# A change to a kernel

A Trainium2 kernel in raw Bass. Each change is traced through the code before it is run; then its result is given, and at the end why.

## The inputs

The reference program's inputs, by name, type and shape:

~~~text
x: float32 [8, 512, 1024]
ctx_2048: float32 [8, 512, 1024]
g_xattn: float32 [1]
g_ffn: float32 [1]
L0_xattn_ssm_kernel: float32 [64, 1024]
L0_xattn_D: float32 [64]
L0_ffn_G: float32 [1024, 8]
L0_ffn_gate_w: float32 [8, 128, 1024]
L0_ffn_up_w: float32 [8, 128, 1024]
L0_ffn_down_w: float32 [8, 1024, 128]
L0_ffn_lora_A: float32 [8, 16, 1024]
L0_ffn_lora_B: float32 [8, 1024, 16]
~~~

## The kernel

This version passes the check below. Parts that the changes do not touch are left out, as marked.

~~~python
from contextlib import ExitStack
import concourse.bass as bass
from concourse import mybir
F32 = mybir.dt.float32
F32R = mybir.dt.float32r
ALU = mybir.AluOpType
ACT = mybir.ActivationFunctionType
AX = mybir.AxisListType
P = 128
B, CH, L = 8, 512, 1024
HD = 8
NH = CH // HD
HT = 2
CT = HT * HD
NT = CH // CT
NC = L // P
IB = HD * B
WR = IB + IB // 2
ND = 4
YC = ND * IB + IB // 2
# ... lines 21 to 30 left out
HALF = 512
E, F, R = 8, 128, 16
# ... lines 33 to 35 left out
WQ = E * WC // NT
BQ = R * L // P * E // NT
WT = WQ + BQ
TOKENS = NT * P
GT = 4
LANDED = 32 * NT // E
SLOTS = 2 * TOKENS // P + E - 1
SG = SLOTS + 1
# ... lines 44 to 55 stand in the diff
    eng.wait_ge(routed.split, done + 1)
    V.tensor_scalar(routed.row_i[:, :, part], routed.block_i[:, :, part], P - 1, None, ALU.bitwise_and).then_inc(routed.split, 1)
    eng.wait_ge(routed.split, done + 2)
    V.tensor_scalar(routed.block_i[:, :, part], routed.block_i[:, :, part], P.bit_length() - 1, None,
                    ALU.logical_shift_right).then_inc(routed.split, 1)
# ... lines 61 to 72 stand in the diff
    def __init__(self, nc, ctx, g_xattn, g_ffn, ident, order, utri, ones, iota, grid, number):
        sb = lambda n, s: ctx.enter_context(nc.sbuf_tensor("const_" + n, s, F32))
        self.g_xattn, self.g_ffn = sb("g_xattn", [P, 1]), sb("g_ffn", [P, 1])
        self.ident, self.utri, self.ones = sb("ident", [P, P]), sb("utri", [P, P]), sb("ones", [P, P])
        self.order = sb("order", [P, E])
        self.iota = sb("iota", [P, P])
        self.grid = sb("grid", [P, SG])
        self.number = sb("number", [P, NT + 1])
        self.first = [(self.ident, ident), (self.g_xattn, g_xattn), (self.g_ffn, g_ffn)]
        self.later = [(self.order, order), (self.utri, utri), (self.ones, ones), (self.iota, iota),
                      (self.grid, grid), (self.number, number)]
class Chosen:
    def __init__(self, nc, ctx):
        sb = lambda n, s, dt=F32: ctx.enter_context(nc.sbuf_tensor(n, s, dt))
# ... lines 87 to 95 left out
class Weights:
    def __init__(self, nc, ctx):
        sb = lambda n, s, dt=F32: ctx.enter_context(nc.sbuf_tensor(n, s, dt))
        self.lb = ctx.enter_context(nc.sbuf_tensor("lora_b", [P, 2, L], F32R))
# ... lines 100 to 104 left out
        sb = lambda n, s, dt=F32: ctx.enter_context(nc.sbuf_tensor(n, s, dt))
# ... lines 106 to 108 left out
        part = bass.AP(tensor=w_d.tensor, offset=w_d.offset + NT // E * e * P * WT + WQ,
                       ap=[[WT, P], [P * WT, NT // E], [1, BQ]])
# ... lines 111 to 115 left out
    def load(self, eng, whi_d, wlo_d, e, singly=False):
# ... lines 117 to 129 left out
        eng.indirect_dma_start(out=self.buffer[k % NB][:], out_offset=None, in_=normed_d,
                               in_offset=bass.IndirectOffsetOnAxis(ap=keep.token[:, k:k + 1], axis=0)) \
            .then_inc(self.landed[k % NB], 16)
class Routed:
    def __init__(self, nc, ctx):
        sb = lambda n, s, dt=F32: ctx.enter_context(nc.sbuf_tensor(n, s, dt))
        I32 = mybir.dt.int32
        self.early, self.late = slice(0, TE), slice(TE, NT)
        self.rows_hi = [sb(f"kvhi{h}", [P, NC, YC], F32R) for h in range(HT)]
        self.rows_lo = [sb(f"kvlo{h}", [P, NC, YC], F32R) for h in range(HT)]
        self.scores, self.weight = sb("scores", [P, NT, E]), sb("weight", [P, NT, 2 * E])
        self.one_hot = sb("one_hot", [P, 2, NT, E])
        self.chosen, self.sums = sb("chosen", [P, NT, E], F32R), sb("sums", [P, E], F32R)
        self.place = sb("place", [P, 2, NT])
        self.row_i, self.block_i = sb("row_i", [P, 2, NT], I32), sb("block_i", [P, 2, NT], I32)
        self.row, self.block = sb("row_f", [P, 2, NT]), sb("block_f", [P, 2, NT])
        self.both = sb("utri_ones", [P, 2 * P], F32R)
        self.utri, self.ones = self.both[:, 0:P], self.both[:, P:2 * P]
        self.before = sb("before", [P, E, E])
# ... lines 149 to 163 stand in the diff
        sb = lambda n, s, dt=F32: ctx.enter_context(nc.sbuf_tensor(n, s, dt))
        sem = lambda n: ctx.enter_context(nc.semaphore(n))
        x_nat = [sb(f"x_nat{p}", [P, L]) for p in range(2)]
        x_new = [sb(f"x_new{p}", [P, L]) for p in range(2)]
        xn = sb("xn", [P, L])
        cT = [sb(f"cT{p}", [P, HT, NC, WR]) for p in range(2)]
        qT = [sb(f"qT{p}", [P, HT, NC, WR]) for p in range(2)]
# ... lines 171 to 182 left out
        ident, gate = constants.ident, constants.g_xattn
# ... lines 184 to 195 left out
        dcol = sb("dcol", [NH, 1])
        gt = sb("gt", [P, 1])
        epsc = sb("epsc", [P, 1])
# ... lines 199 to 210 left out
        Y = [ctx.enter_context(nc.psum_tensor(f"Y{s}", [P, 2, HALF], F32)) for s in range(2)]
        OP = ctx.enter_context(nc.psum_tensor("OP", [P, L], F32))
# ... lines 213 to 223 stand in the diff
        k_sum = sem("k_sum")
        khi_done, klo_done = sem("khi_done"), sem("klo_done")
# ... lines 226 to 238 left out
        shared_ready, common_done = sem("shared_ready"), sem("common_done")
        joined = sem("joined")
        y_ready = sem("y_ready")
        z_done = sem("z_done")
# ... lines 243 to 262 left out
        xt_ready = sem("xt_ready")
        q_done = sem("q_done")
        es = sem("early_step")
        early_exp, early_counted = sem("early_exp"), sem("early_counted")
        sums_ready = sem("sums_ready")
# ... lines 268 to 274 stand in the diff
        stored = [lambda i: 8 * i, lambda i: 8 * i - 8]
        with nc.Block() as block:
            @block.sync
            def _(eng):
                eng.dma_start(krow, k_d).then_inc(k_in, 16)
                eng.dma_start(dcol[:], dskip_d).then_inc(k_in, 16)
# ... lines 281 to 305 left out
                def body(i, p, first=False, last=False):
                    if not first and not last:
                        eng.wait_ge(kv_done, 4 * i)
                        eng.dma_start(cT[1 - p][:], c_d[i + 1]).then_inc(c_in[1 - p], 16)
                    if not first:
                        eng.wait_ge(res_done, i)
                    if not last:
                        eng.dma_start(x_nat[1 - p][:], x_d[i + 1]).then_inc(x_in[1 - p], 16)
                    if not first:
                        eng.dma_start(out_d[i - 1], x_new[1 - p][:]).then_inc(x_out[1 - p], 16)
                    if not last:
                        eng.wait_ge(y_ready, 8 * i + 4)
                        windows(2 * i + 2, 0)
                    if not first:
                        eng.wait_ge(n2_done, i)
                        eng.dma_start(normed_d[i - 1, :, 0:L], n2[1 - p][:]).then_inc(n2_out[1 - p], 16)
                    eng.wait_ge(wlo_done, i + 1)
                    if not last:
                        eng.dma_start(w_raw[:], w_d[i + 1]).then_inc(w_in, 16)
                    eng.dma_start(whi_d[i], w_hi[:].bitcast(F32)).then_inc(w_out, 16)
                    eng.dma_start(wlo_d[i], w_lo[:].bitcast(F32)).then_inc(w_out, 16)
                    if not last:
                        eng.wait_ge(y_ready, 8 * i + 8)
                        windows(2 * i + 3, 1)
# ... lines 330 to 351 left out
            def _(eng):
# ... lines 353 to 380 left out
                def low_difference(n, h):
                    eng.wait_ge(diffhi_done, n + 1)
                    nc.gpsimd.tensor_tensor(diff_lo[h][:], diff[:], diff_hi[h][:].bitcast(F32),
                                            ALU.subtract).then_inc(difflo_done[h], 1)
                def low_w(i):
                    eng.wait_ge(whi_done, i + 1)
                    nc.gpsimd.tensor_tensor(w_lo[:], w_raw[:], w_hi[:].bitcast(F32), ALU.subtract).then_inc(wlo_done, 1)
# ... lines 388 to 395 left out
                def route_early():
# ... lines 397 to 411 stand in the diff
                    if not last:
                        head(i + 1, 1 - p, 0, 16 * (k + 1 + p))
                body(0, 0, 0)
# ... lines 415 to 422 left out
            def _(eng):
                def squares(n, p, h):
# ... lines 425 to 505 left out
                def take_small(i):
# ... lines 507 to 511 left out
                    nc.scalar.copy(gated[0:2 * E, :], XP[0:2 * E, 0:2 * P]).then_inc(small_done, 1)
                eng.wait_ge(k_sum, 1)
                nc.scalar.copy(krow_hi, krow).then_inc(khi_done, 1)
                eng.wait_ge(ks_sum, 1)
                nc.scalar.copy(ksum_hi, ksum).then_inc(kshi_done, 1)
                eng.wait_ge(const_in, 64)
                nc.scalar.activation(gt[:], gate[:], ACT.Tanh).then_inc(gate_ready, 1)
                nc.scalar.activation(routed.gate[:], constants.g_ffn[:], ACT.Tanh).then_inc(routed.gate_done, 1)
                nc.scalar.copy(ag_parts[:, :, 0, :], ag[:]).then_inc(ag_split, 1)
                root(0, 0, 16)
# ... lines 522 to 529 stand in the diff
                    high_w(i)
                    if not first:
                        normalize2(i - 1, 1 - p)
                    if not (isinstance(i, int) and i < 2):
                        take_small(i - 2)
                    if not last:
# ... lines 536 to 543 stand in the diff
                        high_n2(i - 1)
# ... lines 545 to 560 stand in the diff
                high_n2(NT - 1)
# ... lines 562 to 568 stand in the diff
                def multiply(i, p, h, n):
                    s, r = n % 2, ORDER[n]
                    idx = 8 * i + 4 * h + n
                    eng.wait_ge(y_ready, idx + 1)
# ... lines 573 to 577 left out
                    if n in (1, 2):
                        eng.wait_ge(common_done, 2 * i + h + 1)
                        nc.vector.tensor_tensor(y, y, common[h][:], (ALU.add, ALU.subtract)[n - 1]).then_inc(joined, 1)
# ... lines 581 to 620 left out
                def take_lr(i):
                    eng.wait_ge(turned, i + 1)
                    at = slice(i, i + 1) if isinstance(i, int) else bass.ds(i, 1)
                    to = logits[:, at, :].rearrange("p o n -> p (o n)")
                    nc.vector.tensor_reduce(to, view(XP[:], [[1, E], [P, 2], [E, 2]], HALF), AX.XY, ALU.add).then_inc(lr_done, 1)
# ... lines 626 to 642 left out
                nc.vector.tensor_tensor(ag_parts[:, :, 1, :], ag[:], ag_parts[:, :, 0, :].bitcast(F32), ALU.subtract).then_inc(ag_split, 1)
                n = [0]
                V = nc.vector
                def link(ins, name=None):
                    n[0] += 1
                    step_at[name] = n[0]
                    ins.then_inc(es, 1)
                    eng.wait_ge(es, n[0])
# ... lines 651 to 687 stand in the diff
                    total(i, p, 0, 0)
                    if not first:
                        residual(i - 1, 1 - p)
                    multiply(i, p, 0, 1)
                    total(i, p, 0, 1)
                    if not first:
                        invert2(i - 1)
                    multiply(i, p, 0, 2)
                    total(i, p, 0, 2)
                    multiply(i, p, 0, 3)
                    total(i, p, 0, 3)
                    if not (isinstance(i, int) and i < 2):
                        take_lr(i - 2)
                    if not last:
# ... lines 702 to 737 stand in the diff
                    w = slice(d * P, (d + 1) * P)
# ... lines 739 to 741 left out
                def shared(i, h):
# ... lines 743 to 748 left out
                    for a in range(2):
                        for c in range(2):
                            mm = block(OP[:, a * HALF:a * HALF + YC], t_hi[h], t_lo[h], 4 + a - c, diff_hi[h], diff_lo[h], c,
# ... lines 752 to 775 left out
                def transpose_x(i):
# ... lines 777 to 781 left out
                    for c in range(NC):
                        mm = nc.tensor.transpose(XP[:, c * P:(c + 1) * P], xn[:, c * P:(c + 1) * P], ident[:])
                    mm.then_inc(xt_ready, 1)
                def transpose_o(i, p):
                    eng.wait_ge(sum_done, 8 * i + 8)
                    eng.wait_ge(common_done, min(2 * i + 3, 2 * NT) if isinstance(i, int) else 2 * i + 3)
                    for c in range(NC):
                        mm = nc.tensor.transpose(OP[:, c * P:(c + 1) * P], oT[p][:, c, :], ident[:])
                    mm.then_inc(o_ready, 1)
                def transpose_n2(i, p):
# ... lines 792 to 796 left out
                    for c in range(NC):
                        mm = nc.tensor.transpose(XP[:, c * P:(c + 1) * P], n2[p][:, c * P:(c + 1) * P], ident[:])
                    mm.then_inc(n2t_ready, 1)
                def project(i):
                    eng.wait_ge(n2lo_done, i + 1)
                    eng.wait_ge(q_done, min(i + 3, NT) if isinstance(i, int) else i + 3)
                    for c in range(NC):
                        mm = nc.tensor.matmul(XP[0:2 * E, 0:2 * P], ag_parts[:, c].rearrange("p o n -> p (o n)"),
                                              n2_parts[:, c].rearrange("p o n -> p (o n)"), start=c == 0, stop=c == NC - 1)
                    mm.then_inc(ag_ready, 1)
                def turn(i):
                    eng.wait_ge(small_done, i + 1)
                    for half in range(2):
                        mm = nc.tensor.transpose(XP[:, HALF + half * P:HALF + (half + 1) * P],
                                                 gated[:, half * P:(half + 1) * P], ident[:])
# ... lines 812 to 818 stand in the diff
                        transpose_o(i - 1, 1 - p)
                    conv(i, 0, 1)
                    conv(i, 0, 2)
                    if not (isinstance(i, int) and i < 2):
                        project(i - 2)
                    conv(i, 0, 3)
                    shared(i, 1)
                    if not (isinstance(i, int) and i < 2):
                        turn(i - 2)
                    conv(i, 1, 0)
                    if not first:
                        transpose_n2(i - 1, 1 - p)
                    conv(i, 1, 1)
                    conv(i, 1, 2)
                    if not last:
                        transpose_x(i + 1)
                    conv(i, 1, 3)
# ... lines 836 to 867 stand in the diff
def route_tokens(nc, ctx, keep, routed, weights, rows, logits, constants, normed_d, whi_d, wlo_d, bhi_d, blo_d, weight_d, spare_d):
    sb = lambda n, s, dt=F32: ctx.enter_context(nc.sbuf_tensor(n, s, dt))
    sem = lambda n: ctx.enter_context(nc.semaphore(n))
    ps = lambda n, s: ctx.enter_context(nc.psum_tensor(n, s, F32))
    I32 = mybir.dt.int32
    order, iota, grid, number = constants.order, constants.iota, constants.grid, constants.number
    early, late = routed.early, routed.late
    sc, one_hot = routed.scores[:, late], routed.one_hot
    ta, tb = sb("ta", [P, TL, E]), sb("tb", [P, TL, E])
    chosen = sb("late_chosen", [P, TL, E], F32R)
    col, top = sb("col", [P, TL]), [sb(f"top{c}", [P, TL]) for c in range(2)]
    nt, end = sb("nt", [P, E]), sb("end", [P, E])
    begin = sb("begin", [P, E])
# ... lines 881 to 890 stand in the diff
    need_i = sb("need_i", [P, NB, SG], I32)
    CNT, IDX = ps("CNT", [P, HALF]), ps("IDX", [P, HALF])
    UNUSED = ps("UNUSED", [P, HALF])
    TOT = CNT[:, TL * E:(TL + 1) * E]
    weighted = sem("late_weighted")
# ... lines 896 to 900 left out
    token_done = sem("token_done")
# ... lines 902 to 911 stand in the diff
        def link(ins, name=None):
            n[0] += 1
            at[name] = n[0]
            ins.then_inc(rt, 1)
            eng.wait_ge(rt, n[0])
        def tokens(c):
# ... lines 918 to 923 stand in the diff
        eng.wait_ge(ex_done, 1)
        link(V.tensor_reduce(col[:], sc, AX.X, ALU.add))
        link(V.reciprocal(col[:], col[:]))
        link(V.tensor_tensor(sc, sc, tokens(col[:]), ALU.mult))
        for c, left in enumerate((sc, ta[:])):
            oh = one_hot[:, c, late]
# ... lines 930 to 937 left out
        link(V.tensor_tensor(chosen[:], one_hot[:, 0, late], one_hot[:, 1, late], ALU.add), "chosen")
# ... lines 939 to 942 left out
        link(V.tensor_scalar(nti[:], TOT, float(P - 1), float(P), ALU.add, ALU.max))
        link(V.tensor_scalar(nti[:], nti[:], P.bit_length() - 1, None, ALU.logical_shift_right))
        link(V.tensor_copy(nt[:], nti[:]))
# ... lines 946 to 965 stand in the diff
        link(V.tensor_reduce(expert[:], ended[:], AX.X, ALU.add))
# ... lines 967 to 973 left out
        V.tensor_scalar(keep.token[:], IDX[:, 0:SG], -1.0, 0.0, ALU.add, ALU.max).then_inc(token_done, 1)
        link(V.tensor_scalar(spare[:], IDX[:, 0:SG], 0.0, number[:, NT:NT + 1], ALU.is_equal, ALU.mult))
        V.scalar_tensor_tensor(out=keep.dest[:], in0=IDX[:, 0:SG], scalar=-1.0, in1=spare[:], op0=ALU.add,
                               op1=ALU.add)
# ... lines 978 to 986 left out
    def route_sync(eng):
# ... lines 988 to 990 left out
        eng.wait_ge(weighted, 1)
        eng.dma_start(weight_d[:, late], routed.weight[:, late]).then_inc(routed.weight_out, 16)
# ... lines 993 to 999 left out
        eng.wait_ge(keep.tables_done, 1)
# ... lines 1001 to 1027 stand in the diff
        eng.wait_ge(token_done, 1)
        for k in range(NB):
            rows.gather(eng, keep, normed_d, k)
            if k == 1:
                nc.gpsimd.memset(issued[:], 0.0).then_inc(first_rows, 1)
    def route_tensor(eng):
        def idle(count):
# ... lines 1035 to 1063 stand in the diff
    sem = lambda n: ctx.enter_context(nc.semaphore(n))
    ps = lambda n, s: ctx.enter_context(nc.psum_tensor(n, s, F32))
    ident = constants.ident
# ... lines 1067 to 1075 left out
    XT = ps("XU", [P, L])
    GU = [ps(f"GU{p}", [P, HALF]) for p in range(2)]
    D = [ps(f"DD{c}", [P, HALF]) for c in range(2)]
    xt_ready, xhi_done, xlo_done = sem("xt_ready3"), sem("xhi_done3"), sem("xlo_done3")
# ... lines 1080 to 1124 left out
        def slot(k, q, first=False, last=False):
# ... lines 1126 to 1146 left out
        slot(0, 0, first=True)
# ... lines 1148 to 1176 left out
        def slot(k, q, first=False, last=False):
# ... lines 1178 to 1193 left out
        slot(0, 0, first=True)
# ... lines 1195 to 1256 left out
        def slot(k, q, first=False, last=False):
# ... lines 1258 to 1273 left out
        slot(0, 0, first=True)
# ... lines 1275 to 1291 left out
        logits = ctx.enter_context(nc.sbuf_tensor("logits", [P, NT, E], F32))
        constants = Constants(nc, ctx, g1, g2, ident, order, utri, ones, iota, grid, number)
        routed, weights = Routed(nc, ctx), Weights(nc, ctx)
        by_token = normed.rearrange("t p l -> (t p) l")
        weight = by_token.rearrange("(t p) l -> p t l", p=P)[:, :, L:RW]
# ... lines 1297 to 1300 left out
        keep, rows = Chosen(nc, ctx), Rows(nc, ctx)
# ... lines 1302 to 1360 left out
    ins = [nc.dram_tensor("in_" + n, v.shape, mybir.dt.from_np(v.dtype), kind="ExternalInput").ap() for n, v in arrays.items()]
# ... lines 1362 to 1366 left out
~~~

## The check

Each version is built for the chip and then run in the instruction-level simulator with its race detector on. The run must end, and the outputs must be finite and agree with the reference within bounds. A version can fail by a data race, a semaphore race, a deadlock, NaN or inf, wrong values, a read of memory that it has not written, or a refusal by the build. The simulator fills memory that was never written with NaN and refuses most reads of bytes that still belong to an earlier tile. The race detector takes semaphore waits and drains, with what follows from them, as order. Queue order serves between TensorE's matmuls and transposes, except in the row-tile case below; on another engine it does not order a compute instruction's write after an earlier compute instruction's read, whatever the distance. It also counts as data races, when nothing orders them, two engines on one PSUM bank and 32-partition quadrant, reads included; two matmuls from different row tiles of one tiling mode into one bank and quadrant; and two Pool instructions in which different Q7 cores both read or both write the same 16 partitions, the cores being counted from each operand's start partition. A wait on an engine's compute instruction covers its earlier compute instructions. Most reads of SBUF or PSUM bytes last written under another tensor's name are refused, padding included.

## Change 1, to the kernel above

~~~diff
--- before.py
+++ after.py
@@ -44,12 +44,12 @@
 RW = L + 2 * E
 NB = 4
 BACK = SLOTS // NB
-TE = NT - 3
+TE = 22
+TG = -(-TE // GT)
 TL = NT - TE
 def keep_busy(nc, out, weights, moving, count):
     for _ in range(count):
         nc.tensor.matmul(out, weights, moving, start=True, stop=True)
-FIRST_ROWS = ((1, 0), (0, 1))
 def split_places(nc, eng, routed, part, done):
     V = nc.vector
     V.tensor_copy(routed.block_i[:, :, part], routed.place[:, :, part]).then_inc(routed.split, 1)
@@ -61,12 +61,24 @@
     V.tensor_copy(routed.row[:, :, part], routed.row_i[:, :, part]).then_inc(routed.cast, 1)
     eng.wait_ge(routed.split, done + 3)
     V.tensor_copy(routed.block[:, :, part], routed.block_i[:, :, part]).then_inc(routed.blocks, 1)
-def number_rows(engine, routed, constants, c, half, within):
-    tiles = [t for t in range(half * NT // 2, (half + 1) * NT // 2) if within.start <= t < within.stop]
-    for t in tiles:
+ROWS = [(c, t) for c in range(2) for t in range(TE)]
+LATE = [(c, t) for c in range(2) for t in range(TE, NT)]
+ACT_ROWS, DVE_ROWS = ROWS[:28], ROWS[28:]
+ACT_LATE, DVE_LATE, POOL_LATE = LATE[:8], LATE[8:16], LATE[16:]
+def number_rows(engine, routed, constants, rows, done):
+    for c, t in rows:
         ins = engine.tensor_scalar(routed.numbered(c, t), constants.iota[:], routed.row[:, c, t:t + 1],
                                    constants.number[:, t:t + 1], ALU.is_equal, ALU.mult)
-    ins.then_inc(routed.rows_done[c][half], 1)
+    ins.then_inc(done, 1)
+def square_rows(nc, routed, constants, squares, rows, done):
+    for n, (c, t) in enumerate(rows):
+        ins = nc.scalar.activation(squares[:, n, :], constants.iota[:], ACT.Square, bias=routed.row[:, c, t:t + 1], scale=-1.0)
+    ins.then_inc(done, 1)
+def clip_rows(nc, routed, constants, squares, rows, done):
+    for n, (c, t) in enumerate(rows):
+        ins = nc.scalar.activation(routed.numbered(c, t), squares[:, n, :], ACT.Relu, bias=constants.number[:, t:t + 1],
+                                   scale=-2.0 * TOKENS)
+    ins.then_inc(done, 1)
 def view(ap, dims, shift=0):
     return bass.AP(tensor=ap.tensor, offset=ap.offset + shift, ap=[list(ap.ap[0])] + [list(d) for d in dims])
 class Constants:
@@ -149,15 +161,16 @@
         self.gate = sb("gt2", [P, 1])
         sem = lambda n: ctx.enter_context(nc.semaphore(n))
         self.gate_done = sem("gate2_done")
-        self.rows_done = [[sem(f"rows_done{c}{half}") for half in range(2)] for c in range(2)]
+        self.rows_act, self.rows_dve, self.rows_pool = sem("rows_act"), sem("rows_dve"), sem("rows_pool")
         self.placed = sem("placed")
         self.cleared = sem("cleared")
         self.cast, self.split, self.blocks = sem("cast"), sem("split"), sem("blocks")
         self.weight_out = sem("weight_out")
     def numbered(self, c, t):
-        half, at = t // (NT // 2), t % (NT // 2)
-        rows = (self.rows_hi, self.rows_lo)[half][c][:].rearrange("p c y -> p (c y)")
-        return rows[:, at * P:(at + 1) * P]
+        n = c * TE + t if t < TE else 2 * TE + c * TL + t - TE
+        held = NC * YC // P
+        tensor = (self.rows_hi[0], self.rows_lo[0], self.rows_hi[1], self.rows_lo[1])[n // held]
+        return tensor[:].rearrange("p c y -> p (c y)")[:, n % held * P:(n % held + 1) * P]
 def attend(nc, logits, constants, routed, weights, weight_d, bhi_d, blo_d, x_d, c_d, k_d, dskip_d, ag_d, w_d, khi_d, klo_d, kshi_d, kslo_d, out_d, normed_d, whi_d, wlo_d):
     ctx = ExitStack()
     with ctx:
@@ -213,11 +226,11 @@
         XP = ctx.enter_context(nc.psum_tensor("XP", [P, L], F32))
         shared_y = view(OP[:], [[HALF, 2], [1, YC]])
         early, late = routed.early, routed.late
-        free = qT[0][:].rearrange("p h c w -> p (h c w)")
-        left, mark, product = [free[:, n * TE * E:(n + 1) * TE * E].rearrange("p (t e) -> p t e", e=E) for n in range(3)]
-        ranked = free[:, 3 * TE * E:5 * TE * E].rearrange("p (c t e) -> p c t e", c=2, e=E)
-        best = routed.place[:, 0, early]
-        CNT = Y[0][:, 0, 0:NT * E]
+        left, mark, product = [sb(n, [P, TE, E]) for n in ("left", "mark", "product")]
+        ranked = sb("early_ranked", [P, 2, TE, E])
+        best = sb("best", [P, TE])
+        apart = xn[:].rearrange("p (n r) -> p n r", r=P)
+        CNT = Y[0][:, 0, YC:YC + TG * GT * E]
         later_in = sem("later_in")
         const_in = sem("const_in")
         k_in = sem("k_in")
@@ -268,7 +281,8 @@
         weighted, weight_zero = sem("weighted"), sem("weight_zero")
         less_done, sums_done = sem("less_done"), sem("sums_done")
         chosen_zero, product_done = sem("chosen_zero"), sem("product_done")
-        groups = sb("groups", [P, NT // GT, E], F32R)
+        groups = sb("groups", [P, TG, E], F32R)
+        row_squares = sem("row_squares")
         step_at = {}
         def kernel_window(d, n, row, width):
             return bass.AP(tensor=d.tensor, offset=n * row, ap=[[1, P], [1, width]])
@@ -397,15 +411,12 @@
                     eng.wait_ge(routed.gate_done, 1)
                     nc.gpsimd.memset(weights.lb[:].bitcast(F32), 0.0).then_inc(weights.lb_zero, 1)
                     nc.gpsimd.memset(routed.weight[:, late], 0.0).then_inc(routed.cleared, 1)
-                    nc.gpsimd.memset(routed.chosen[:, late].bitcast(F32), 0.0).then_inc(chosen_zero, 1)
                     eng.wait_ge(sums_done, 1)
                     nc.gpsimd.tensor_tensor(product[:], routed.scores[:, early], routed.chosen[:, early].bitcast(F32),
                                             ALU.mult).then_inc(product_done, 1)
-                    eng.wait_ge(routed.cast, 1)
-                    for c, half in FIRST_ROWS:
-                        number_rows(nc.gpsimd, routed, constants, c, half, early)
                 head(0, 0, 0, 16)
                 nc.gpsimd.memset(routed.weight[:, early], 0.0).then_inc(weight_zero, 1)
+                nc.gpsimd.memset(routed.chosen[:, TE:TG * GT].bitcast(F32), 0.0).then_inc(chosen_zero, 1)
                 def body(i, p, k, last=False):
                     head(i, p, 1, 16 * (k + 1))
                     low_w(i)
@@ -522,8 +533,11 @@
                 normalize(0, 0)
                 head(0, 0, 0)
                 take_q(0, 0)
-                def body(i, p, k, first=False, last=False):
+                def body(i, p, k, first=False, last=False, weigh=False):
                     take_common(2 * i, 0)
+                    if weigh:
+                        eng.wait_ge(less_done, 1)
+                        nc.scalar.activation(routed.scores[:, early], routed.scores[:, early], ACT.Exp).then_inc(early_exp, 1)
                     head(2 * i + 1, p, 1)
                     if not first:
                         root2(i - 1, 1 - p)
@@ -536,8 +550,12 @@
                         root(i + 1, 1 - p, 16 * (k + 1 + p))
                     take_common(2 * i + 1, 1)
                     if last:
-                        eng.wait_ge(less_done, 1)
-                        nc.scalar.activation(routed.scores[:, early], routed.scores[:, early], ACT.Exp).then_inc(early_exp, 1)
+                        eng.wait_ge(routed.cast, 1)
+                        eng.wait_ge(xt_ready, NT)
+                        square_rows(nc, routed, constants, apart, ACT_ROWS[:4], row_squares)
+                        eng.wait_ge(y_ready, 8 * NT - 4)
+                        eng.wait_ge(row_squares, 1)
+                        clip_rows(nc, routed, constants, apart, ACT_ROWS[:4], routed.rows_act)
                     if not last:
                         head(2 * i + 2, 1 - p, 0)
                     if not first:
@@ -545,16 +563,27 @@
                     if not last:
                         normalize(i + 1, 1 - p)
                         take_q(i + 1, 1 - p)
+                eng.wait_ge(later_in, 16 * len(constants.later))
+                nc.scalar.copy(routed.utri, constants.utri[:]).then_inc(sums_ready, 1)
+                nc.scalar.copy(routed.ones, constants.ones[:]).then_inc(sums_ready, 1)
                 body(0, 0, 0, first=True)
                 body(1, 1, 0)
-                with eng.Fori(1, NT // 2 - 1) as k:
+                with eng.Fori(1, NT // 2 - 4) as k:
                     for p in range(2):
                         body(2 * k + p, p, k)
+                body(NT - 8, 0, NT // 2 - 4)
+                body(NT - 7, 1, NT // 2 - 4, weigh=True)
+                body(NT - 6, 0, NT // 2 - 3)
+                body(NT - 5, 1, NT // 2 - 3)
+                body(NT - 4, 0, NT // 2 - 2)
+                body(NT - 3, 1, NT // 2 - 2)
                 body(NT - 2, 0, NT // 2 - 1)
                 body(NT - 1, 1, NT // 2 - 1, last=True)
-                nc.scalar.copy(routed.utri, constants.utri[:]).then_inc(sums_ready, 1)
-                nc.scalar.copy(routed.ones, constants.ones[:]).then_inc(sums_ready, 1)
-                nc.scalar.activation(dcol[:], epsc[0:NH, :], ACT.Sqrt)
+                for n in range(3):
+                    rows = ACT_ROWS[4 + 8 * n:12 + 8 * n]
+                    square_rows(nc, routed, constants, apart, rows, row_squares)
+                    eng.wait_ge(row_squares, n + 2)
+                    clip_rows(nc, routed, constants, apart, rows, routed.rows_act)
                 take_small(NT - 2)
                 root2(NT - 1, 1)
                 normalize2(NT - 1, 1)
@@ -562,7 +591,7 @@
                 nc.scalar.activation(dcol[:], epsc[0:NH, :], ACT.Exp)
                 eng.wait_ge(weight_zero, 1)
                 eng.wait_ge(product_done, 1)
-                nc.scalar.mul(routed.weight[:, early, 0:E], product, routed.gate[:, 0:1]).then_inc(weighted, 1)
+                nc.scalar.mul(routed.weight[:, early, 0:E], product[:], routed.gate[:, 0:1]).then_inc(weighted, 1)
                 take_small(NT - 1)
             @block.vector
             def _(eng):
@@ -651,37 +680,45 @@
                 def tokens(c):
                     return c.rearrange("p (t o) -> p t o", o=1).to_broadcast([P, TE, E])
                 sc = routed.scores[:, early]
-                def start_early():
-                    link(V.tensor_reduce(best, logits[:, early], AX.X, ALU.max))
-                    V.tensor_tensor(sc, logits[:, early], tokens(best), ALU.subtract).then_inc(less_done, 1)
-                def scale_early():
+                def less_than_best():
+                    link(V.tensor_reduce(best[:], logits[:, early], AX.X, ALU.max))
+                    V.tensor_tensor(sc, logits[:, early], tokens(best[:]), ALU.subtract).then_inc(less_done, 1)
+                def scale():
                     eng.wait_ge(early_exp, 1)
-                    link(V.tensor_reduce(best, sc, AX.X, ALU.add))
-                    link(V.reciprocal(best, best))
-                    link(V.tensor_tensor(sc, sc, tokens(best), ALU.mult))
-                def choose_early(c):
-                    src, oh = (sc, left)[c], routed.one_hot[:, c, early]
-                    link(V.tensor_reduce(best, src, AX.X, ALU.max))
-                    link(V.tensor_tensor(mark, src, tokens(best), ALU.is_equal))
-                    link(V.tensor_tensor(mark, mark, constants.order[:].rearrange("p (o e) -> p o e", o=1)
+                    link(V.tensor_reduce(best[:], sc, AX.X, ALU.add))
+                    link(V.reciprocal(best[:], best[:]))
+                    link(V.tensor_tensor(sc, sc, tokens(best[:]), ALU.mult))
+                def choose(c):
+                    src, oh = (sc, left[:])[c], routed.one_hot[:, c, early]
+                    link(V.tensor_reduce(best[:], src, AX.X, ALU.max))
+                    link(V.tensor_tensor(mark[:], src, tokens(best[:]), ALU.is_equal))
+                    link(V.tensor_tensor(mark[:], mark[:], constants.order[:].rearrange("p (o e) -> p o e", o=1)
                                          .to_broadcast([P, TE, E]), ALU.mult))
-                    link(V.tensor_reduce(best, mark, AX.X, ALU.max))
-                    link(V.tensor_tensor(oh, mark, tokens(best), ALU.is_equal))
-                    if c == 0:
-                        link(V.scalar_tensor_tensor(out=left, in0=oh, scalar=-2.0, in1=sc, op0=ALU.mult, op1=ALU.add))
-                def count_early():
+                    link(V.tensor_reduce(best[:], mark[:], AX.X, ALU.max))
+                    link(V.tensor_tensor(oh, mark[:], tokens(best[:]), ALU.is_equal))
+                def choose_first():
+                    choose(0)
+                    link(V.scalar_tensor_tensor(out=left[:], in0=routed.one_hot[:, 0, early], scalar=-2.0, in1=sc,
+                                                op0=ALU.mult, op1=ALU.add))
+                def choose_second():
+                    choose(1)
+                def count():
                     link(V.tensor_tensor(routed.chosen[:, early], routed.one_hot[:, 0, early], routed.one_hot[:, 1, early], ALU.add))
                     eng.wait_ge(chosen_zero, 1)
                     with nc.allow_low_precision("counts up to 32 are exact"):
-                        link(V.tensor_reduce(groups[:], routed.chosen[:].bitcast(F32).rearrange("p (g t) e -> p g e t", t=GT), AX.X, ALU.add), "chosen")
+                        link(V.tensor_reduce(groups[:], routed.chosen[:, 0:TG * GT].bitcast(F32).rearrange("p (g t) e -> p g e t", t=GT), AX.X, ALU.add), "chosen")
                         V.tensor_reduce(routed.sums[:], groups[:].bitcast(F32).rearrange("p g e -> p e g"), AX.X, ALU.add).then_inc(sums_done, 1)
-                def place_early():
+                def rank():
                     eng.wait_ge(early_counted, 1)
-                    link(V.tensor_tensor(ranked, routed.one_hot[:, :, early],
+                    link(V.tensor_tensor(ranked[:], routed.one_hot[:, :, early],
                                          CNT[:, 0:TE * E].rearrange("p (o t e) -> p o t e", o=1, e=E).to_broadcast([P, 2, TE, E]), ALU.mult))
-                    link(V.tensor_reduce(routed.place[:, :, early], ranked, AX.X, ALU.add))
+                    link(V.tensor_reduce(routed.place[:, :, early], ranked[:], AX.X, ALU.add))
+                def place():
                     split_places(nc, eng, routed, early, 0)
-                def body(i, p, k, first=False, last=False, starts=False):
+                    link(V.tensor_tensor(routed.before[:], constants.iota[:, 0:E].rearrange("p (o e) -> p o e", o=1).to_broadcast([P, E, E]),
+                                         constants.iota[:, 0:E].rearrange("p (e o) -> p e o", o=1).to_broadcast([P, E, E]),
+                                         ALU.is_lt))
+                def body(i, p, k, first=False, last=False, route=None):
                     if not first:
                         total(i - 1, 1 - p, 1, 3)
                     multiply(i, p, 0, 0)
@@ -702,36 +739,38 @@
                         invert(i + 1)
                     multiply(i, p, 1, 0)
                     total(i, p, 1, 0)
-                    if starts:
-                        start_early()
                     if not first:
                         low_n2(i - 1)
                     multiply(i, p, 1, 1)
                     total(i, p, 1, 1)
+                    if route is not None:
+                        route()
                     multiply(i, p, 1, 2)
                     total(i, p, 1, 2)
                     multiply(i, p, 1, 3)
                 body(0, 0, 0, first=True)
                 body(1, 1, 0)
-                with eng.Fori(1, NT // 2 - 1) as k:
+                with eng.Fori(1, NT // 2 - 4) as k:
                     for p in range(2):
                         body(2 * k + p, p, k)
-                body(NT - 2, 0, NT // 2 - 1, starts=True)
+                eng.wait_ge(later_in, 16 * len(constants.later))
+                body(NT - 8, 0, NT // 2 - 4, route=less_than_best)
+                body(NT - 7, 1, NT // 2 - 4, route=scale)
+                body(NT - 6, 0, NT // 2 - 3, route=choose_first)
+                body(NT - 5, 1, NT // 2 - 3, route=choose_second)
+                body(NT - 4, 0, NT // 2 - 2, route=count)
+                body(NT - 3, 1, NT // 2 - 2, route=rank)
+                body(NT - 2, 0, NT // 2 - 1, route=place)
                 body(NT - 1, 1, NT // 2 - 1, last=True)
                 total(NT - 1, 1, 1, 3)
-                scale_early()
+                number_rows(nc.vector, routed, constants, DVE_ROWS[:4], routed.rows_dve)
                 residual(NT - 1, 1)
-                choose_early(0)
+                take_lr(NT - 2)
+                number_rows(nc.vector, routed, constants, DVE_ROWS[4:9], routed.rows_dve)
                 invert2(NT - 1)
-                choose_early(1)
-                count_early()
-                take_lr(NT - 2)
+                number_rows(nc.vector, routed, constants, DVE_ROWS[9:], routed.rows_dve)
                 low_n2(NT - 1)
-                place_early()
                 take_lr(NT - 1)
-                link(V.tensor_tensor(routed.before[:], constants.iota[:, 0:E].rearrange("p (o e) -> p o e", o=1).to_broadcast([P, E, E]),
-                                     constants.iota[:, 0:E].rearrange("p (e o) -> p e o", o=1).to_broadcast([P, E, E]),
-                                     ALU.is_lt))
             @block.tensor
             def _(eng):
                 def block(out, w_hi, w_lo, d, m_hi, m_lo, c, start=False, stop=False):
@@ -812,7 +851,22 @@
                     mm.then_inc(turned, 1)
                 eng.wait_ge(const_in, 64)
                 transpose_x(0)
-                def body(i, p, first=False, last=False):
+                def count():
+                    eng.wait_ge(sums_ready, 2)
+                    eng.wait_ge(es, step_at["chosen"])
+                    by_group = routed.chosen[:, 0:TG * GT].rearrange("p (g t) e -> p g t e", t=GT)
+                    nc.tensor.matmul(CNT, routed.utri, routed.chosen[:, 0:TG * GT].rearrange("p t e -> p (t e)"), start=True, stop=False)
+                    grouped = CNT.rearrange("p (g t e) -> p g t e", t=GT, e=E)
+                    for s in range(1, GT):
+                        nc.tensor.matmul(grouped[:, :, s:GT, :], routed.ones, by_group[:, :, 0:GT - s, :], start=False, stop=False)
+                    for s in range(1, TG):
+                        mm = nc.tensor.matmul(grouped[:, s:TG], routed.ones,
+                                              groups[:, 0:TG - s, :].rearrange("p g (o e) -> p g o e", o=1)
+                                              .to_broadcast([P, TG - s, GT, E]), start=False, stop=s == TG - 1)
+                    mm.then_inc(early_counted, 1)
+                def body(i, p, first=False, last=False, counts=False):
+                    if counts:
+                        count()
                     shared(i, 0)
                     conv(i, 0, 0)
                     if not first:
@@ -836,32 +890,23 @@
                 body(0, 0, first=True)
                 eng.wait_ge(ag_split, 2)
                 body(1, 1)
-                with eng.Fori(1, NT // 2 - 1) as k:
+                with eng.Fori(1, NT // 2 - 2) as k:
                     for p in range(2):
                         body(2 * k + p, p)
+                body(NT - 4, 0)
+                body(NT - 3, 1, counts=True)
                 body(NT - 2, 0)
                 body(NT - 1, 1, last=True)
                 eng.wait_ge(z_done, 8 * NT - 1)
                 def idle(count):
                     keep_busy(nc, Y[0][:, 1, 0:2 * P], t_hi[0][:, 0:P], t_hi[0][:, 0:2 * P], count)
-                idle(40)
+                idle(33)
                 transpose_o(NT - 1, 1)
                 project(NT - 2)
                 turn(NT - 2)
-                idle(30)
+                idle(26)
                 transpose_n2(NT - 1, 1)
-                eng.wait_ge(sums_ready, 2)
-                eng.wait_ge(es, step_at["chosen"])
-                nc.tensor.matmul(CNT, routed.utri, routed.chosen[:].rearrange("p t e -> p (t e)"), start=True, stop=False)
-                grouped = CNT.rearrange("p (g t e) -> p g t e", t=GT, e=E)
-                by_group = routed.chosen[:].rearrange("p (g t) e -> p g t e", t=GT)
-                for s in range(1, GT):
-                    nc.tensor.matmul(grouped[:, :, s:GT, :], routed.ones, by_group[:, :, 0:GT - s, :], start=False, stop=False)
-                for s in range(1, NT // GT):
-                    mm = nc.tensor.matmul(grouped[:, s:NT // GT], routed.ones,
-                                          groups[:, 0:NT // GT - s, :].rearrange("p g (o e) -> p g o e", o=1)
-                                          .to_broadcast([P, NT // GT - s, GT, E]), start=False, stop=s == NT // GT - 1)
-                mm.then_inc(early_counted, 1)
+                idle(16)
                 project(NT - 1)
                 idle(3)
                 turn(NT - 1)
@@ -881,10 +926,10 @@
     nti = sb("nti", [P, E], I32)
     sums = sb("late_sums", [P, E, E])
     ranked = sb("ranked", [P, 2, TL, E])
-    opening = sb("opening", [P, 2 * NT, E])
+    opening = [sb("opening", [P, 2, TE, E]), sb("late_opening", [P, 2, TL, E])]
     slot = sb("slot_f", [P, 2, NT])
     is_slot = sb("is_slot", [P, 2, NT, SG], F32R)
-    squares = sb("squares", [P, NT // 2, P])
+    squares = sb("squares", [P, len(ACT_LATE), P])
     ended = sb("ended", [P, SG, E])
     expert, spare = sb("expert", [P, SG]), sb("spare", [P, SG])
     began, last, shift = sb("began", [P, SG]), sb("last", [P, SG]), sb("shift", [P, NB, SG])
@@ -902,10 +947,10 @@
     idx_done = sem("idx_done")
     squared = sem("squared")
     begin_done = sem("begin_done")
-    slots_done = [[sem(f"slots_done{c}{half}") for half in range(2)] for c in range(2)]
+    slots_done = sem("slots_done")
     spare_out = keep.spare_out
     at = {}
-    PIECES = (1, 0), (0, 1), (1, 1), (0, 0)
+    PIECES = (0, slice(0, 8)), (0, slice(8, TE)), (1, slice(0, TE))
     def route_vector(eng):
         n = [0]
         V = nc.vector
@@ -918,6 +963,16 @@
             return c.rearrange("p (t o) -> p t o", o=1).to_broadcast([P, TL, E])
         def experts(c):
             return c.rearrange("p (o e) -> p o e", o=1).to_broadcast([P, TL, E])
+        def open_slots(part, n, have):
+            link(V.tensor_tensor(opening[n][:], one_hot[:, :, part],
+                                 begin[:].rearrange("p (c t e) -> p c t e", c=1, t=1).to_broadcast([P, 2, part.stop - part.start, E]), ALU.mult))
+            link(V.tensor_reduce(slot[:, :, part], opening[n][:], AX.X, ALU.add))
+            eng.wait_ge(routed.blocks, have)
+            link(V.tensor_tensor(slot[:, :, part], slot[:, :, part], routed.block[:, :, part], ALU.add))
+        def compare(c, part):
+            dims = [P, part.stop - part.start, SG]
+            return V.tensor_tensor(is_slot[:, c, part], slot[:, c, part].rearrange("p (t o) -> p t o", o=1).to_broadcast(dims),
+                                   grid[:].rearrange("p (o s) -> p o s", o=1).to_broadcast(dims), ALU.is_equal)
         lg = logits[:, late]
         link(V.tensor_reduce(col[:], lg, AX.X, ALU.max))
         link(V.tensor_tensor(sc, lg, tokens(col[:]), ALU.subtract), "logits")
@@ -946,20 +1001,19 @@
         link(V.tensor_tensor(sums[:], routed.before[:], nt[:].rearrange("p (o e) -> p o e", o=1).to_broadcast([P, E, E]), ALU.mult))
         link(V.tensor_reduce(begin[:], sums[:], AX.X, ALU.add))
         V.tensor_tensor(end[:], begin[:], nt[:], ALU.add).then_inc(begin_done, 1)
+        open_slots(early, 0, 1)
+        for c, part in PIECES[:2]:
+            compare(c, part).then_inc(slots_done, 1)
         link(V.tensor_tensor(ranked[:], one_hot[:, :, late],
                              CNT[:, 0:TL * E].rearrange("p (o t e) -> p o t e", o=1, e=E).to_broadcast([P, 2, TL, E]), ALU.mult))
         link(V.tensor_reduce(routed.place[:, :, late], ranked[:], AX.X, ALU.add))
         split_places(nc, eng, routed, late, 3)
-        link(V.tensor_tensor(opening[:], one_hot[:].rearrange("p c t e -> p (c t) e"),
-                             begin[:].rearrange("p (o e) -> p o e", o=1).to_broadcast([P, 2 * NT, E]), ALU.mult))
-        link(V.tensor_reduce(slot[:].rearrange("p c t -> p (c t)"), opening[:], AX.X, ALU.add))
-        eng.wait_ge(routed.blocks, 2)
-        link(V.tensor_tensor(slot[:], slot[:], routed.block[:], ALU.add))
-        for c, half in PIECES:
-            part = slice(half * NT // 2, (half + 1) * NT // 2)
-            V.tensor_tensor(is_slot[:, c, part], slot[:, c, part].rearrange("p (t o) -> p t o", o=1).to_broadcast([P, NT // 2, SG]),
-                            grid[:].rearrange("p (o s) -> p o s", o=1).to_broadcast([P, NT // 2, SG]),
-                            ALU.is_equal).then_inc(slots_done[c][half], 1)
+        compare(*PIECES[2]).then_inc(slots_done, 1)
+        eng.wait_ge(routed.cast, 2)
+        number_rows(V, routed, constants, DVE_LATE, routed.rows_dve)
+        open_slots(late, 1, 2)
+        for c in range(2):
+            compare(c, late).then_inc(slots_done, 1)
         eng.wait_ge(begin_done, 1)
         link(V.tensor_tensor(ended[:], grid[:].rearrange("p (s o) -> p s o", o=1).to_broadcast([P, SG, E]),
                              end[:].rearrange("p (o e) -> p o e", o=1).to_broadcast([P, SG, E]), ALU.is_ge))
@@ -1001,27 +1055,18 @@
     def route_scalar(eng):
         eng.wait_ge(rt, at["logits"])
         nc.scalar.activation(sc, sc, ACT.Exp).then_inc(ex_done, 1)
-        tiles = range(NT // 2)
-        for part in (tiles[:8], tiles[8:]):
-            for t in part:
-                ins = nc.scalar.activation(squares[:, t, :], iota[:], ACT.Square, bias=routed.row[:, 0, t:t + 1], scale=-1.0)
-            ins.then_inc(squared, 1)
         eng.wait_ge(rt, at["weights"])
         eng.wait_ge(routed.cleared, 1)
         nc.scalar.mul(routed.weight[:, late, 0:E], tb[:], routed.gate[:, 0:1]).then_inc(weighted, 1)
-        for n, part in enumerate((tiles[:8], tiles[8:])):
-            eng.wait_ge(squared, n + 1)
-            for t in part:
-                ins = nc.scalar.activation(routed.numbered(0, t), squares[:, t, :], ACT.Relu, bias=number[:, t:t + 1],
-                                           scale=-2.0 * TOKENS)
-        ins.then_inc(routed.rows_done[0][0], 1)
+        eng.wait_ge(routed.cast, 2)
+        square_rows(nc, routed, constants, squares, ACT_LATE, squared)
+        eng.wait_ge(squared, 1)
+        clip_rows(nc, routed, constants, squares, ACT_LATE, routed.rows_act)
     def route_gpsimd(eng):
-        number_rows(nc.gpsimd, routed, constants, 1, 1, early)
-        eng.wait_ge(routed.cast, 2)
-        number_rows(nc.gpsimd, routed, constants, 0, 1, late)
-        number_rows(nc.gpsimd, routed, constants, 1, 1, late)
         for b in range(NB):
             eng.dma_start(keep.opened[0:1, b, :], normed_d[0:1, 0:E]).then_inc(keep.scattered[b], 16)
+        eng.wait_ge(routed.cast, 2)
+        number_rows(nc.gpsimd, routed, constants, POOL_LATE, routed.rows_pool)
         eng.wait_ge(routed.weight_out, 32)
         for b in range(NB):
             eng.wait_ge(keep.scattered[b], 16)
@@ -1035,29 +1080,34 @@
             keep_busy(nc, UNUSED[:, 0:2 * P], routed.ones, routed.both[:], count)
         nc.tensor.matmul(CNT[:, 0:(TL + 1) * E], routed.ones, routed.sums[:].rearrange("p (o e) -> p o e", o=1)
                          .to_broadcast([P, TL + 1, E]), start=True, stop=False)
-        idle(25)
+        idle(30)
         eng.wait_ge(rt, at["chosen"])
         for s in range(TL):
             nc.tensor.matmul(CNT[:, (s + 1) * E:(TL + 1) * E], routed.ones,
                              chosen[:, s].rearrange("p (o e) -> p o e", o=1).to_broadcast([P, TL - s, E]), start=False, stop=False)
         nc.tensor.matmul(CNT[:, 0:TL * E], routed.utri, chosen[:].rearrange("p t e -> p (t e)"), start=False,
                          stop=True).then_inc(cnt_done, 1)
-        waits = {(1, 0): 1, (0, 1): 1, (1, 1): 1, (0, 0): 1}
-        first = True
-        idle(40)
-        for c, half in PIECES:
-            eng.wait_ge(routed.rows_done[c][half], waits[c, half])
-            eng.wait_ge(slots_done[c][half], 1)
-            for t in range(half * NT // 2, min((half + 1) * NT // 2, TE)):
-                nc.tensor.matmul(IDX[:, 0:SG], routed.numbered(c, t), is_slot[:, c, t, :], start=first, stop=False)
-                first = False
-        for c in range(2):
-            eng.wait_ge(routed.rows_done[c][1], 2)
-            for t in range(TE, NT):
-                mm = nc.tensor.matmul(IDX[:, 0:SG], routed.numbered(c, t), is_slot[:, c, t, :], start=False,
-                                      stop=c == 1 and t == NT - 1)
+        def listed(c, t, first=False, last=False):
+            return nc.tensor.matmul(IDX[:, 0:SG], routed.numbered(c, t), is_slot[:, c, t, :], start=first, stop=last)
+        idle(34)
+        eng.wait_ge(routed.rows_act, 4)
+        eng.wait_ge(routed.rows_dve, 3)
+        for n, (c, part) in enumerate(PIECES):
+            eng.wait_ge(slots_done, n + 1)
+            for t in range(part.start, part.stop):
+                listed(c, t, first=n == 0 and t == 0)
+        eng.wait_ge(slots_done, 5)
+        eng.wait_ge(routed.rows_dve, 4)
+        for c, t in DVE_LATE:
+            listed(c, t)
+        eng.wait_ge(routed.rows_pool, 1)
+        for c, t in POOL_LATE:
+            listed(c, t)
+        eng.wait_ge(routed.rows_act, 5)
+        for c, t in ACT_LATE:
+            mm = listed(c, t, last=(c, t) == ACT_LATE[-1])
         mm.then_inc(idx_done, 1)
-        idle(55)
+        idle(48)
     return route_sync, route_gpsimd, route_scalar, route_vector, route_tensor
 def experts_on_slots(nc, ctx, keep, constants, weights, rows, whi_d, wlo_d, bhi_d, blo_d, normed_d, rows_d):
     sb = lambda n, s, dt=F32: ctx.enter_context(nc.sbuf_tensor(n, s, dt))
~~~

### Trace

1. The diff, in order.
   - Constants: TE=22, TG=6, TL=10, so TG*GT=24 tiles and NT=32.
   - Row numbering: 44 early rows split into 28 ACT and 16 DVE; 20 late rows split 8/8/4 over ACT, DVE and Pool. New helpers `square_rows` and `clip_rows`.
   - Routed: semaphores rows_act, rows_dve, rows_pool; `numbered` packs 18 blocks per kv tensor.
   - attend buffers: left, mark, product, early_ranked and best become own tensors; `apart` views xn; CNT moves to `Y[0][:, 0, YC:YC + TG * GT * E]`; groups becomes [P,6,8].
   - Pool: number_rows removed, chosen memset moved and widened to tiles 22..23.
   - ACT: exp moved to body NT-7, first rows in the last body, three batches of eight after it, utri/ones copies moved ahead.
   - DVE: routing spread over bodies 24..30, rows numbered in the tail.
   - PE: `count` runs ahead of body 29, idle counts change.
   - Late routing: slots_done becomes one counter, pieces reordered, listing order rewritten.

2. Index check on `numbered`. held = 8*288//128 = 18. Early n runs 0..43, late n = 44 + c*10 + t-22 runs 44..63. Blocks 0..17 lie in rows_hi[0], 18..35 in rows_lo[0], 36..53 in rows_hi[1], 54..63 in rows_lo[1]; the last ends at 10*128=1280 of 2304 columns. No two (c,t) share a block, and no block leaves its tensor.

3. Are rows_hi[0] and rows_lo[0] free when ACT writes them? ACT waits `eng.wait_ge(y_ready, 8 * NT - 4)`, which is 252, and `multiply` shows idx = 8i+4h+n with a wait of idx+1. 252 therefore means all four h=0 convolutions of tile 31 are complete. ACT rows 0..27 stay in the h=0 tensors, if `conv` indexes them by h; its body is left out. The DVE rows 36..43 in rows_hi[1] come after multiply(31,1,3), which waits 256. That closes on the printed waits.

4. Semaphore totals. rows_act gets 1 in the last body, 3 in the loop and 1 late: `wait_ge(rows_act, 4)` and then 5 agree. rows_dve gets 3 early, then 1: 3 and 4 agree. slots_done gets 2 + 1 + 2 = 5, with piece waits 1, 2, 3 and then 5. Pool gives rows_pool 1. The counts balance, so no deadlock comes from here.

5. CNT geometry. YC=288 and 24*8=192 columns give 288..479 of half 0 in Y[0]. Half 0 is 512 fp32 columns, a whole 2 KiB bank, so the width is legal. The columns are disjoint from the 0..287 that the convolutions use, but the bank is the same one.

6. Does that bank sharing meet a concurrent access? DVE in body 28 (`route=count`) issues multiply(28,1,1), total, then `count()`, whose tensor_reduce of groups is step "chosen", and only then multiply(28,1,2). There `s, r = n % 2` gives s=0, so it works on Y[0]. PE in body 28 goes on to conv(28,1,3), then `body(NT - 3, 1, counts=True)` calls `count()` first. Its waits are `sums_ready, 2` and `es, step_at["chosen"]`. Both are met before multiply(28,1,2) has run. The first matmul then writes CNT with `start=True` in bank Y[0] half 0.

7. Could an earlier PE wait cover multiply(28,1,2)? conv(28,1,3) writes Y[1], whose previous user is n=1; with two Y buffers its needed release is multiply(28,1,1). The wait lines inside `conv` are left out, but a wait on multiply(28,1,2) is not required by the two-buffer rotation. On printed lines, count's write and that DVE access are unordered.

8. The read side. DVE body 29 has `route=rank` after total(29,1,1). `eng.wait_ge(early_counted, 1)` orders it after the count matmuls, and then tensor_tensor reads CNT, in bank Y[0] half 0. Meanwhile multiply(29,1,0) has already released Y[0], and PE moves to conv(29,1,2), which writes Y[0] columns 0..287 on the same partitions. DVE consumes that result only after `route()`. Nothing printed makes PE wait for rank's read: the es step after it is waited on by DVE alone. The Trainium skill's page "PSUM — Partial Sum Buffer" says two engines on one bank and quadrant collide even at disjoint columns, and that guarding must be by bank. The column separation of step 5 does not help.

9. Are CNT's data otherwise preserved? `start=True` of the later convolutions clears written bits over the bank but leaves bytes, and the count group closed before them. Values would survive; the fault is concurrency only.

10. ACT scratch reuse. In the loop, n=0 squares rows into `apart` slots 0..7, waits row_squares 2, and clips from slots 0..7 with an increment of rows_act. n=1 then squares into slots 0..7 again. Its last wait was row_squares 2, which covers the squares of n=0 and not their clips. Is there any wait on rows_act in ACT? None is printed between the two calls in the loop, and the loop is wholly visible. The check states that a non-TensorE queue does not order a write after an earlier read. So square n=1 against clip n=0, and n=2 against n=1, are unordered write-after-read pairs on xn. `split_places` shows the guarded form: it waits done+2 before overwriting block_i, which row_i's instruction read.

11. Remaining places. chosen tiles 22..23 are zeroed by Pool and awaited through chosen_zero before the group reduce. DVE's late write of chosen uses its own late_chosen tensor. iota, number and order are awaited on DVE by `later_in` before body 24. DVE's row read after split_places is covered by the following link. Relu with scale -8192 gives number when the square is 0 and, at 1 or more, at most 4096-8192, clipped to 0. New operands are SBUF for Pool, and none is PSUM. The attend space total cannot be formed from the printed lines.

12. Weighing. Values, counts and indices hold. Two kinds of unordered access stand: the CNT columns sharing Y[0]'s bank with running convolutions (met first, at tiles 28 and 29), and the reuse of `apart` with no wait on the clips, which is fully visible and holds on every schedule. The forecast is that the race detector reports a data race.

Verdict before the run: it fails with a data race (chance of passing: 4 in 100).

### Result

The version failed with a data race.

~~~text
PsumBankConflict: PSUM bank conflict (core 0): DVE READ(Y0) and the earlier PE WRITE(Y0) both use PSUM bank 0, partitions 0-31, and nothing orders them: the earlier instruction is PE instruction #6534 and engine DVE is only synchronized with PE instructions through #6509.
Prior Instruction I-4258 :  PE Matmult out=[dt.float32@Y0_set+416:[[1024, 128], [1, 64]]] in=[dt.float32r@groups_set:[[48, 128], [8, 2], [0, 4], [1, 8]], dt.float32r@utri_ones_set+128:[[256, 128], [1, 128]]] start_tensor_calc=False stop_tensor_calc=False tile_size=(128, 128) tile_position=(0, 0) 
Current Instruction I-2630 : DVE TensorTensor wait:S[common_done]>=58 out=[dt.float32@Y0_set:[[1024, 128], [512, 2], [1, 288]]] in=[dt.float32@Y0_set:[[1024, 128], [512, 2], [1, 288]], dt.float32@common1_set:[[576, 128], [1, 576]]] op=AluOpType.subtract  update:S[joined]++1
~~~

## Trying a fix

Step 6 found this fault: the message's `common_done` of 58 is 2*28+1+1, so I-2630 is `multiply(28,1,2)`, and matmul I-4258 is `count`'s, writing CNT columns 416..479 through `groups`. Steps 8 and 10 name rank's read and the unguarded `apart` reuse, mended too.

~~~diff
--- before.py
+++ after.py
@@ -582,4 +582,5 @@
                 for n in range(3):
                     rows = ACT_ROWS[4 + 8 * n:12 + 8 * n]
+                    eng.wait_ge(routed.rows_act, n + 1)
                     square_rows(nc, routed, constants, apart, rows, row_squares)
                     eng.wait_ge(row_squares, n + 2)
@@ -711,4 +712,5 @@
                 def rank():
                     eng.wait_ge(early_counted, 1)
+                    eng.wait_ge(y_ready, 8 * (NT - 3) + 7)
                     link(V.tensor_tensor(ranked[:], routed.one_hot[:, :, early],
                                          CNT[:, 0:TE * E].rearrange("p (o t e) -> p o t e", o=1, e=E).to_broadcast([P, 2, TE, E]), ALU.mult))
@@ -855,4 +857,5 @@
                     eng.wait_ge(sums_ready, 2)
                     eng.wait_ge(es, step_at["chosen"])
+                    eng.wait_ge(z_done, 8 * (NT - 4) + 7)
                     by_group = routed.chosen[:, 0:TG * GT].rearrange("p (g t) e -> p g t e", t=GT)
                     nc.tensor.matmul(CNT, routed.utri, routed.chosen[:, 0:TG * GT].rearrange("p t e -> p (t e)"), start=True, stop=False)
~~~

`z_done` 231 likely releases Y[0] after `multiply(28,1,2)`; `y_ready` 239 puts rank between `conv(29,1,2)` and the multiply that releases the bank. `rows_act` 1, 2, 3 guards each reuse of `apart`. Each awaited increment has its producer ahead without needing the waiter, so no deadlock is expected. The left-out increment of `z_done` and faults hidden in the later row numbering remain the risks, but a pass is more likely. Chance of passing: 77 in 100.

The patched version passed the check.

The run confirms the three waits together; none was tested alone, and the patched version was not run on a chip. That `z_done` counts one per multiply rested on left-out lines, as the forecast admits. The patch cures the reported fault by order and keeps the change's layout. It also adds order elsewhere: `shared(29, 0)`, which works on OP, now stands behind PE's wait for `z_done` as well, and rank waits for `conv(29, 1, 2)`.

## Why change 1 failed

The deciding rule is bank by quadrant, stated by the check and by the Trainium skill's "PSUM — Partial Sum Buffer": two engines on one bank and quadrant need order, and disjoint columns do not help. A chip would be at risk too: the page says overlapping TensorE and VectorE accesses raise `PSUM_COLLISION`, with wrong reads and mostly dropped writes. Before the change the count stood after the last convolutions, with "chosen" linked after all DVE multiplies.

The trace in hindsight. The forecast before the first run was right. Step 6 decided it: it names the reported DVE access against `count()`, though through its first matmul, where the message names a later one, that of s=4. Step 1 is wrong to say that the Pool memset of `chosen` was widened: it went from the three tiles 29..31 to the two tiles 22..23. Other numbers recount correctly: 252, 288..479, block ranges, and semaphore totals 5 and 4.

Steps 3, 7 and 8 leaned on the left-out `conv`. The result settles step 7's doubt. Step 8's `rank` pair is likely real, and step 10's `apart` reuse stands in the printed lines, but neither was reported; the patched version orders both. Step 10 missed that the first loop batch also overwrites the last body's four clipped slots; the wait for `rows_act` at 1 when n=0 covers them.

To carry over. When a result is parked in unused columns of a PSUM bank that a running pipeline shares, check that accesses by different engines to the same bank and 32-partition quadrant are ordered on both sides, whatever their columns: the new write after the other engine's previous access, and the next pipeline write and the new read against each other.
